# A change to a kernel

A Trainium2 kernel in raw Bass. Each change is traced through the code before it is run; then its result is given, and at the end why.

## The inputs

The reference program's inputs, by name, type and shape:

~~~text
x: float32 [6250, 256]
src: int32 [100000]
dst: int32 [100000]
edge_weight: float32 [100000]
L0_gnn_W0: float32 [256, 256]
L0_gnn_b0: float32 [256]
L0_gnn_g0: float32 [256]
L0_gnn_beta0: float32 [256]
L0_gnn_W1: float32 [256, 256]
L0_gnn_b1: float32 [256]
L0_gnn_g1: float32 [256]
L0_gnn_beta1: float32 [256]
L0_ffn_Wr: float32 [256, 8]
L0_ffn_br: float32 [8]
L0_ffn_ln_g: float32 [8, 256]
L0_ffn_ln_b: float32 [8, 256]
L0_ffn_W1: float32 [8, 256, 1024]
L0_ffn_b1: float32 [8, 1024]
L0_ffn_W2: float32 [8, 1024, 256]
L0_ffn_b2: float32 [8, 256]
L1_gnn_W_self: float32 [256, 256]
L1_gnn_b_self: float32 [256]
L1_gnn_W_msg: float32 [256, 256]
L1_gnn_b_msg: float32 [256]
L1_gnn_ln_gamma: float32 [256]
L1_gnn_ln_beta: float32 [256]
L1_ffn_attention_mask: float32 [8, 1, 1, 512]
L1_ffn_wr: float32 [256, 1]
L1_ffn_br: float32 [1]
L1_ffn_w1: float32 [256, 1024]
L1_ffn_b1: float32 [1024]
L1_ffn_w2: float32 [1024, 256]
L1_ffn_b2: float32 [256]
~~~

## The kernel

This version passes the check below. Parts that the changes do not touch are left out, as marked.

~~~python
from contextlib import ExitStack
import numpy as np
import concourse.bass as bass
from concourse import mybir
ALU = mybir.AluOpType
ACT = mybir.ActivationFunctionType
AX = mybir.AxisListType.X
F32 = mybir.dt.float32
BF16 = mybir.dt.bfloat16
F16 = mybir.dt.float16
U16 = mybir.dt.uint16
I32 = mybir.dt.int32
P = 128
N = 6250
D = 256
KB = D // P
H = 1024
HB = H // P
NT = -(-N // P)
LAST = N - (NT - 1) * P
E = 100000
EC = 784
EROWS = E // EC
ETAIL = E - EROWS * EC
EU = 8
GROUPS = 4
SU = GROUPS * EU
HALF, QUARTERS = 4, 4
NCH = -(-((E + NT * (P - 1)) // P) // SU) * SU
QW = NCH + SU
# ... lines 31 to 38 stand in the diff
LOW = 1 << LOWBITS
EX = 8
TOP = 2
FT = 256
MOE_TILES = (TOP * N + EX * (FT - 1)) // FT
KEEP = N // 2 - 1
MOD_TILES = -(-KEEP // FT)
EPS = 1e-5
# ... lines 47 to 54 stand in the diff
        self.eng, self.sem, self.n, self.base = eng, sem, 0, 0
    def done(self, ins):
        ins.then_inc(self.sem, 1)
        self.n += 1
    def settle(self, but=0):
        self.eng.wait_ge(self.sem, self.base + self.n - but)
    def link(self, ins):
        self.done(ins)
        self.settle()
    def enter(self, i, per):
        self.start, self.per, self.base = self.n, per, i * per
    def leave(self, iterations):
        assert self.n - self.start == self.per, (self.n - self.start, self.per)
        self.n, self.base = self.start + iterations * self.per, 0
def gate(eng, sem, value, passed):
    eng.wait_ge(sem, value)
    eng.sem_inc(passed, 1)
class PoolWait:
    def __init__(self, p, pool, sem):
        self.p, self.pool, self.sem = p, pool, sem
        p.nc.gpsimd.memset(p.idle[:], 0.0).then_inc(sem, 1)
        pool.wait_ge(sem, 1)
    def __call__(self, sem, value, before):
        self.pool.wait_ge(self.sem, before + 1)
        self.pool.wait_ge(sem, value)
# ... lines 80 to 85 left out
class Program:
    def __init__(self, nc, ctx):
        self.nc, self.ctx, self.names, self.stage = nc, ctx, 0, ""
    def sb(self, name, shape, dt=F32, ctx=None):
        return (ctx or self.ctx).enter_context(self.nc.sbuf_tensor(self.stage + name, shape, dt))
    def ps(self, name, shape, ctx):
        return ctx.enter_context(self.nc.psum_tensor(self.stage + name, shape, F32))
    def sem(self, name, ctx):
        return self.nc.alloc_semaphore(self.stage + name)
def sort_edges_and_normalize(p, io, dram):
    nc = p.nc
    with ExitStack() as ctx:
# ... lines 98 to 141 stand in the diff
            c.done(nc.gpsimd.memset(p.ident[:], 0.0))
            c.done(nc.gpsimd.memset(p.before[:], 1.0))
# ... lines 144 to 155 stand in the diff
            nc.gpsimd.affine_select(out=p.before[:], in_=p.before[:], compare_op=ALU.is_gt, fill=0.0, base=0,
# ... lines 157 to 164 stand in the diff
                act.dma_start(wload[:, k, :, :], weights[k].rearrange("(b p) d -> p b d", p=P)).then_inc(s_wload, 16)
            for k in range(4):
                for kb in range(KB):
# ... lines 168 to 198 stand in the diff
            sp.wait_ge(s_xpad, 1)
            sp.dma_start(xb[:, 0:NT - 1, :], tiles(io["x"], 0, NT - 1)).then_inc(s_x, 16)
            sp.dma_start(xb[0:LAST, NT - 1, :], rows(io["x"], NT - 1, LAST)).then_inc(s_x, 16)
            sp.wait_ge(s_zero, 1)
            zeros = 0
            for name in ("moe_in", "moe_out", "mod_in", "mod_out"):
                flat = dram[name].rearrange("(g r) d -> g (r d)", r=4)
                total = flat.shape[0]
                first = 0 if name.endswith("in") else total - P // 4
                for g in range(first, total, P):
                    n = min(P, total - g)
                    sp.dma_start(flat[g:g + n, :], zero[0:n, :]).then_inc(s_zero, 16)
                    zeros += 1
            send_steps(sp, norm.made(), dram["xn"], xb, s_xnout)
            sp.wait_ge(s_xnout, 16 * STEPS)
            small = 0
            with nc.allow_non_contiguous_dma("small parameters"):
                for dst, source in p.small:
                    sp.dma_start(dst, source).then_inc(s_small, 16)
                    small += 1
            sp.wait_ge(s_small, 16 * small)
            sp.wait_ge(s_zero, 1 + 16 * zeros)
        @block.tensor
        def _(pe):
            def place(slot, start=False, stop=False):
                for part in range(2):
                    for half in range(2):
                        mm = nc.tensor.matmul(placed[part][:, half, 0:NCH // 2],
                                              hot[:, slot, NCH + part * P:NCH + (part + 1) * P],
# ... lines 228 to 234 stand in the diff
                    n = k * KB + kb
                    if n >= 2:
                        pe.wait_ge(s_wcopied, n - 1)
                    for jb in range(KB):
# ... lines 239 to 267 stand in the diff
            nc.vector.memset(fill, NONE << KEYBITS).then_inc(s_fill, 1)
            nc.vector.memset(xb[:, NT - 1, :], 0.0).then_inc(s_xpad, 1)
            nc.vector.memset(zero, 0.0).then_inc(s_zero, 1)
# ... lines 271 to 362 stand in the diff
                    norm.take(flat(xb[:, bass.ds(U * i + u, 1), :]), U * i + u).then_inc(s_dve, 1)
            c.n += NT
# ... lines 365 to 370 stand in the diff
class RowNorm:
    def __init__(self, p, ctx):
        self.p = p
        tag = f"n{p.names}"
        p.names += 1
        self.stats = p.sb(tag + "stats", [P, NT, 6], F32, ctx)
        self.mean = p.sb(tag + "mean", [P, NT], F32, ctx)
        self.half = p.sb(tag + "half", [P, NT], F32, ctx)
# ... lines 379 to 384 left out
    def take(self, row, t):
        return self.p.nc.vector.bn_stats(self.stats[:, bass.ds(t, 1), :].rearrange("p a s -> p (a s)"), row)
    def finish(self, dve, c):
        v, st = self.p.nc.vector, self.stats
        c.done(v.tensor_tensor(self.mean[:], st[:, :, 1], st[:, :, 4], ALU.add))
        c.done(v.tensor_tensor(self.half[:], st[:, :, 1], st[:, :, 4], ALU.subtract))
        c.done(v.tensor_tensor(self.var[:], st[:, :, 2], st[:, :, 5], ALU.add))
        c.settle()
        c.done(v.tensor_scalar(self.mean[:], self.mean[:], 0.5, None, ALU.mult))
        c.done(v.tensor_tensor(self.half[:], self.half[:], self.half[:], ALU.mult))
        c.done(v.tensor_scalar(self.var[:], self.var[:], 4.0 / D, None, ALU.mult))
        c.settle()
        c.link(v.tensor_tensor(self.var[:], self.var[:], self.half[:], ALU.add))
        v.tensor_scalar(self.var[:], self.var[:], 0.25, None, ALU.mult).then_inc(self.s_var, 1)
# ... lines 399 to 401 left out
    def apply(self, dve, buf, out):
        v = self.p.nc.vector
        v.scalar_tensor_tensor(out=self.shift[:], in0=self.mean[:], scalar=-1.0, in1=self.rstd[:],
                               op0=ALU.mult, op1=ALU.mult).then_inc(self.s_shift, 1)
        with dve.Fori(0, STEPS) as i:
            for u in range(self.BY_DVE):
                t = bass.ds(U * i + u, 1)
                v.tensor_scalar(flat(out[:, t, :]), flat(buf[:, t, 0:D]), self.mean[:, t], self.rstd[:, t],
                                ALU.subtract, ALU.mult).then_inc(self.s_by_dve, 1)
    def apply_rest(self, act, buf, out):
        act.wait_ge(self.s_shift, 1)
        with act.Fori(0, STEPS) as i:
            for u in range(self.BY_DVE, U):
                t = bass.ds(U * i + u, 1)
                self.p.nc.scalar.activation(flat(out[:, t, :]), flat(buf[:, t, 0:D]), ACT.Identity,
                                            bias=self.shift[:, t], scale=self.rstd[:, t]).then_inc(self.s_by_act, 1)
    def made(self):
        return [(self.s_by_dve, self.BY_DVE), (self.s_by_act, U - self.BY_DVE)]
    def root(self, act):
        act.wait_ge(self.s_var, 1)
        self.p.nc.scalar.activation(self.rstd[:], self.var[:], ACT.Sqrt, bias=self.p.eps[:, 0:1]).then_inc(self.s_std, 1)
def flat(ap):
    return ap.rearrange("p a d -> p (a d)")
def send_steps(sp, made, dram, buf, sem):
    with sp.Fori(0, STEPS) as i:
        for counted, per in made:
            sp.wait_ge(counted, per * i + per)
        sp.dma_start(dram[bass.ds(P * U * i, P * U), :].rearrange("(t p) d -> p t d", p=P),
                     buf[:, bass.ds(U * i, U), 0:D]).then_inc(sem, 16)
class Binning:
    def __init__(self, p, ctx, bins, chunks):
# ... lines 433 to 435 left out
        self.count = p.sb(tag + "count", [P, bins], F32, ctx)
        self.start = p.sb(tag + "start", [P, bins], F32, ctx)
        self.total = p.sb(tag + "total", [P, 2 * bins + 2], F32, ctx)
        self.total_i = p.sb(tag + "total_i", [P, bins + 1], I32, ctx)
        self.full = p.sb(tag + "full", [P, bins + 1], F32, ctx)
        self.cum = p.sb(tag + "cum", [P, bins], F32, ctx)
        self.onesb = p.sb(tag + "onesb", [P, bins], F32, ctx)
        self.ended = p.sb(tag + "ended", [P, chunks], F32, ctx)
        self.ps = p.ps(tag + "ps", [P, 512], ctx)
        self.psrow = p.ps(tag + "psrow", [P, 1024], ctx)
        self.s_count = p.sem(tag + "s_count", ctx)
# ... lines 447 to 449 left out
        self.s_ended = p.sem(tag + "s_ended", ctx)
        self.s_row = p.sem(tag + "s_row", ctx)
    def products(self, pe, k, count, s_count):
        p, nc, B = self.p, self.p.nc, self.bins
        pe.wait_ge(s_count, k + 1)
        nc.tensor.matmul(self.ps[:, 0:B], p.before[:], self.count[:], start=True, stop=True)
        nc.tensor.matmul(self.ps[:, 64:64 + B], p.ones[:], self.count[:], start=True, stop=True)
        nc.tensor.matmul(self.ps[0:B, 128:129], self.count[:], p.ones[:, 0:1], start=True, stop=True).then_inc(self.s_sums, 1)
        pe.wait_ge(self.s_whole, k + 1)
        nc.tensor.matmul(self.ps[0:B, 192:193], p.upto[0:B, 0:B], self.full[0:B, B:B + 1],
                         start=True, stop=True).then_inc(self.s_cum, 1)
        pe.wait_ge(self.s_ended, k + 1)
        for a in range(0, self.chunks, 512):
            n = min(512, self.chunks - a)
            last = nc.tensor.matmul(self.psrow[0:1, a:a + n], p.ones[0:B, 0:1], self.ended[0:B, a:a + n],
                                    start=True, stop=True)
        last.then_inc(self.s_row, 1)
    def starts(self, dve, c, k, shift, chunk):
        p, nc, B = self.p, self.p.nc, self.bins
        c.done(nc.vector.memset(self.onesb[:], 1.0))
        c.done(nc.vector.memset(self.total[:], 0.0))
        c.settle()
        dve.wait_ge(self.s_sums, k + 1)
        c.done(nc.vector.tensor_copy(self.start[:], self.ps[:, 0:B]))
        c.done(nc.vector.tensor_scalar(self.total[:, 0:B], self.ps[:, 64:64 + B], float(chunk - 1), None, ALU.add))
        c.done(nc.vector.tensor_scalar(self.total[0:B, B:B + 1], self.ps[0:B, 128:129], float(chunk - 1), None, ALU.add))
        c.settle()
        c.link(nc.vector.tensor_copy(self.total_i[:], self.total[:, 0:B + 1]))
        c.link(nc.vector.tensor_single_scalar(self.total_i[:], self.total_i[:], shift, ALU.arith_shift_right))
        c.link(nc.vector.tensor_copy(self.full[:], self.total_i[:]))
        nc.vector.tensor_tensor_scan(self.cum[:], self.onesb[:], self.full[:, 0:B], 0.0,
                                     ALU.mult, ALU.add).then_inc(self.s_whole, 1)
        dve.wait_ge(self.s_whole, k + 1)
        c.link(nc.vector.tensor_tensor(self.cum[:], self.cum[:], self.full[:, 0:B], ALU.subtract))
        c.link(nc.vector.tensor_scalar(self.cum[:], self.cum[:], float(chunk), -1.0, ALU.mult, ALU.add))
        c.link(nc.vector.tensor_tensor(self.start[:], self.start[:], self.cum[:], ALU.add))
    def table(self, dve, c, k, row):
        p, nc, B, M = self.p, self.p.nc, self.bins, self.chunks
        dve.wait_ge(self.s_cum, k + 1)
        c.link(nc.vector.tensor_copy(self.total[0:B, B + 1:B + 2], self.ps[0:B, 192:193]))
        nc.vector.tensor_scalar(self.ended[0:B, :], p.chunk_no[0:B, 0:M], self.total[0:B, B + 1:B + 2], None,
                                ALU.is_ge).then_inc(self.s_ended, 1)
        dve.wait_ge(self.s_row, k + 1)
        c.link(nc.vector.tensor_scalar(row[0:1, 0:M], self.psrow[0:1, 0:M], float(B - 1), None, ALU.min))
def unpack_table(p, table, fields):
    nc = p.nc
    with ExitStack() as ctx:
        raw = p.sb(f"raw{fields}", [P, QW, fields], I32, ctx)
        loc_i = p.sb(f"loc_i{fields}", [P, QW], I32, ctx)
        s_raw, s_dve = p.sem("s_raw", ctx), p.sem("s_dve", ctx)
        block = ctx.enter_context(nc.Block())
        @block.sync
        def _(sp):
            sp.dma_start(raw[:], table.rearrange("(p q) a -> p q a", p=P)).then_inc(s_raw, 16)
# ... lines 504 to 516 left out
def sum_over_edges(p, source, order, weighted, own=None):
    nc = p.nc
    with ExitStack() as ctx:
        cols = D if weighted else D + 1
# ... lines 521 to 523 left out
        spare = p.sb("spare", [P, 4], F32, ctx)
# ... lines 525 to 559 left out
        def _(act):
            def fill(h, c0):
                nc.scalar.activation(row_slot[:, h * EU:(h + 1) * EU], p.edge_row[:, bass.ds(c0, EU)],
                                     ACT.Copy).then_inc(s_rows[h], 1)
# ... lines 564 to 596 left out
        def _(pe):
            pe.wait_ge(s_ready, 1)
            def step(i, owns):
                for k in range(PER):
# ... lines 601 to 604 left out
                    for j in range(HALF):
                        n = k * HALF + j
                        mm = nc.tensor.matmul(sums[k % 2][j], onehot[:, (k % QUARTERS) * HALF + j, :], got[:, n, :],
                                              start=True, stop=True)
                        q = n // (SU // 2)
                        if n % (SU // 2) == 3 and q < owns:
                            mm.then_inc(s_sum, 1)
                            pe.wait_ge(s_put, 2 * i + q + 1)
                            for kb in range(KB):
                                last = nc.tensor.transpose(ps_flip[q][:, kb * P:(kb + 1) * P],
# ... lines 615 to 627 left out
        def _(dve):
            def build(k, c, built):
                out = onehot[:, k * HALF:(k + 1) * HALF, :]
                number = p.iota[:].unsqueeze(1).to_broadcast([P, HALF, P])
                local = p.edge_local[:, bass.ds(c, HALF)].unsqueeze(2).to_broadcast([P, HALF, P])
                ins = nc.vector.tensor_tensor(out, number, local, ALU.is_equal)
                if weighted:
                    ins.then_inc(s_built, 1)
                    dve.wait_ge(s_built, built)
                    weight = p.edge_weight[:, bass.ds(c, HALF)].unsqueeze(2).to_broadcast([P, HALF, P])
# ... lines 638 to 664 left out
BANK = [0, 1, 2, 0, 1, 2, 3]
class Project:
    def __init__(self, p, ctx, rhs, cols, put, take, then):
        self.p, self.rhs, self.cols, self.put, self.take, self.then = p, rhs, cols, put, take, then
        n = len(rhs)
        self.slots = p.sb("pr_rows", [P, U, n, D], F32, ctx)
        self.flip = p.sb("pr_flip", [P, U, n * D], F32, ctx)
        self.spare = p.sb("pr_spare", [P, 6], F32, ctx)
# ... lines 673 to 711 left out
    def pe(self, pe):
        nc, n = self.p.nc, len(self.rhs)
        def flip(t, u):
            pe.wait_ge(self.s_put, n * t + n)
            pe.wait_ge(self.s_copied, t + 1)
            for k in range(n):
                for kb in range(KB):
                    last = nc.tensor.transpose(self.ps_flip[BANK[u]][:, (k * KB + kb) * P:(k * KB + kb + 1) * P],
# ... lines 720 to 723 left out
        def tile(t, u, more):
# ... lines 725 to 728 left out
            for k in range(n):
                for kb in range(KB):
                    last = nc.tensor.matmul(self.ps_out[BANK[u]][:, 0:self.cols],
# ... lines 732 to 743 left out
class Scatter:
    def __init__(self, p, ctx, table, addr, fields):
        self.p, self.table, self.source, self.fields = p, table, addr, fields
        self.addr = p.sb("sc_addr", [P, SSTEP], I32, ctx)
        self.rec = p.sb("sc_rec", [P, SSTEP, len(fields)], I32, ctx)
# ... lines 749 to 751 left out
    def run(self, pool, parts):
# ... lines 753 to 755 left out
        def fill(h, step):
            slots, columns = slice(h * SE, (h + 1) * SE), bass.ds(SSTEP * step + h * SE, SE)
# ... lines 758 to 768 left out
        for n, (first, end, gate) in enumerate(parts):
# ... lines 770 to 788 left out
def gnn_dense(p, wk, mean_of_edges, row_bias, gamma, beta, func, residual, copy, scatters):
    nc, v = p.nc, p.nc.vector
    with ExitStack() as ctx:
        deg = p.sb("g_deg", [P, NT], F32, ctx)
        norm, norm2 = RowNorm(p, ctx), RowNorm(p, ctx)
# ... lines 794 to 808 left out
        s_dve, s_scaled, s_active = s("s_dve"), s("s_scaled"), s("s_active")
# ... lines 810 to 989 left out
        row = p.sb("d_row", [P, U, D], F32, ctx)
        slot = p.sb("d_slot", [P, U, TOP], I32, ctx)
        s = lambda name: p.sem("d_" + name, ctx)
        s_idle, s_start = s("s_idle"), s("s_start")
        s_full = [s(f"s_full{u}") for u in range(U)]
# ... lines 995 to 1029 left out
        slot = p.sb("c_slot", [P, U, TOP], I32, ctx)
        s = lambda name: p.sem("c_" + name, ctx)
        s_idle, s_dve, s_sent = s("s_idle"), s("s_dve"), s("s_sent")
# ... lines 1033 to 1142 left out
            def load(t, k):
                sp.dma_start(xin[:, k, :, :], at(x_dram, t)).then_inc(s_x[k], 16)
                if experts:
                    e = expert(sp, t)
                    sp.dma_start(w1[:, k, :, :], W1[bass.ds(e, 1)].rearrange("a (b p) h -> (a p) b h", p=P)).then_inc(s_w[k], 16)
                    sp.dma_start(w2[:, k, :, :], W2[bass.ds(e, 1)].rearrange("a (b p) d -> (a p) b d", p=P)).then_inc(s_w[k], 16)
# ... lines 1149 to 1242 left out
        weight = p.share[:, 0, :]
# ... lines 1244 to 1365 left out
        p.ident, p.before, p.upto, p.ones, p.iota = (p.sb(n, [P, P]) for n in ("ident", "before", "upto", "ones", "iota"))
        p.chunk_no, p.part_no, p.node_no = p.sb("chunk_no", [P, NCH]), p.sb("part_no", [P, 1]), p.sb("node_no", [P, NT])
        p.eps, p.idle = p.sb("eps", [P, 1]), p.sb("idle", [1, 2])
        p.acc, p.xb = p.sb("acc", [P, NT, D + 1]), p.sb("xb", [P, NT, D])
        p.edge_row, p.edge_local, p.edge_weight = p.sb("edge_row", [P, QW], I32), p.sb("edge_local", [P, QW]), p.sb("edge_weight", [P, QW])
# ... lines 1371 to 1379 left out
        p.tile_of = [p.sb(f"tile_of{k}", [1, NCH], I32) for k in range(2)]
        p.norm_in, p.norm_out = RowNorm(p, ctx), RowNorm(p, ctx)
        p.table1 = dram["table1"]
        p.small = [(p.Wr[:], io["L0_ffn_Wr"].rearrange("(b p) e -> p b e", p=P)),
                   (p.br[:], io["L0_ffn_br"].partition_broadcast(P)),
                   (p.mod_br[:], io["L1_ffn_br"].partition_broadcast(P)),
                   (p.mod_wr[:], io["L1_ffn_wr"].rearrange("(b p) e -> p b e", p=P)),
                   (p.mod_b1[:], columns(io["L1_ffn_b1"]))]
# ... lines 1388 to 1392 left out
        for name, row in row_params.items():
# ... lines 1394 to 1425 left out
    arrays, io = {}, {}
# ... lines 1427 to 1429 left out
        io[name] = nc.dram_tensor(f"in_{name}", a.shape, mybir.dt.from_np(a.dtype), kind="ExternalInput").ap()
# ... lines 1431 to 1434 left out
~~~

## The check

Each version is built for the chip and then run in the instruction-level simulator with its race detector on. The run must end, and the outputs must be finite and agree with the reference within bounds. A version can fail by a data race, a semaphore race, a deadlock, NaN or inf, wrong values, a read of memory that it has not written, or a refusal by the build. The simulator fills memory that was never written with NaN and refuses most reads of bytes that still belong to an earlier tile.

## Change 1, to the kernel above

~~~diff
--- before.py
+++ after.py
@@ -31,8 +31,10 @@
 SE = 7
 SGROUPS = 7
 SSTEP = SGROUPS * SE
-PARTS = ((0, 98), (98, 441), (441, EC))
-SENT = PARTS[-1][0]
+SENT = 392
+PLACED = EC - SENT
+MID = EC // 2
+EVEN = EROWS // 16 * 16
 KEYBITS = 13
 NONE = P
 LOWBITS = 9
@@ -47,8 +49,8 @@
 ROUNDS, WAYS = 4, 15
 U = 7
 STEPS = NT // U
-PLACED = (EC - SENT) // NT
-assert PLACED * NT == EC - SENT and SENT % SSTEP == 0
+TWICE = 64 + NT
+assert PLACED == MID and PLACED % U == 0 and SENT % SSTEP == 0
 assert STEPS * U == NT and EC % SSTEP == 0 and MOE_TILES % 2 == 0
 class Chain:
     def __init__(self, eng, sem):
@@ -98,44 +100,63 @@
         key = [p.sb(f"key{k}", [P, EC], I32, ctx) for k in range(2)]
         weight = p.weight1
         win_i = p.sb("win_i", [P, EC], I32, ctx)
-        win = p.sb("win", [P, EC], BF16, ctx)
-        mask = p.sb("mask", [P, 3, EC], BF16, ctx)
-        ones_row = p.sb("ones_row", [P, EC], BF16, ctx)
+        win = p.sb("win", [P, EC], F16, ctx)
+        mask = p.sb("mask", [P, U, EC], F16, ctx)
+        ones_row = p.sb("ones_row", [P, MID], F16, ctx)
         pos = p.sb("pos", [P, EC], F32, ctx)
         pos_i = p.sb("pos_i", [P, EC], I32, ctx)
         lane = p.sb("lane", [P, EC], I32, ctx)
         local = p.sb("local_sh", [P, EC], I32, ctx)
         addr = [p.sb("addr0", [P, EC], I32, ctx), p.addr1]
         rec = [p.sb("rec0", [P, EC], I32, ctx), p.rec1]
-        count = p.sb("count", [P, NT], F32, ctx)
+        running, base_i = pos_i[:].bitcast(F32), lane
+        before = p.sb("before16", [P, P], F16, ctx)
+        before_twice = p.sb("before_twice", [NT, TWICE], F32, ctx)
+        strip = p.sb("strip", [P, NT - 1 + TWICE], F16, ctx)
+        chosen = p.sb("chosen", [TWICE, NT], F16, ctx)
+        total = p.sb("total", [P, 4], F32, ctx)
+        total_i = p.sb("total_i", [P, 1], I32, ctx)
+        full, start, ended_at = (total[:, k:k + 1] for k in range(1, 4))
         room = p.acc[:].rearrange("p t d -> p (t d)")
         fill = room[:, 0:2 * QW].bitcast(I32)
         zero = room[:, 2 * QW:2 * QW + 4 * D]
         wload = room[:, 2 * QW + 4 * D:2 * QW + 4 * D + 4 * KB * D].rearrange("p (k b d) -> p k b d", k=4, b=KB)
         xb = p.xb
         norm = RowNorm(p, ctx)
-        spare = p.sb("spare", [P, PLACED], F32, ctx)
+        spare = p.sb("spare", [P, 2 * U + 1], F32, ctx)
         used = 2 * QW + 4 * D + 4 * KB * D
-        rank = room[:, used:used + 2 * EC].rearrange("p (b c) -> p b c", b=2)
-        used += 2 * EC
-        hot = room[:, used:used + PLACED * (NCH + 3 * P) // 2].bitcast(F16).rearrange("p (b c) -> p b c", b=PLACED)
-        edge_col, edge_lane = (p.edge_weight[:, k * (EC - SENT):(k + 1) * (EC - SENT)] for k in range(2))
-        edge_high, edge_low = (p.edge_row[:, k * (EC - SENT):(k + 1) * (EC - SENT)].bitcast(F32) for k in range(2))
+        hot = room[:, used:used + U * (NCH + 3 * P) // 2].bitcast(F16).rearrange("p (b c) -> p b c", b=U)
+        used += U * (NCH + 3 * P) // 2
+        base = room[:, used:used + EC // 2].bitcast(F16)
+        used += EC // 2
+        ended = room[0:NT, used:used + NCH]
+        edge_col, edge_lane = (p.edge_weight[:, k * PLACED:(k + 1) * PLACED] for k in range(2))
+        edge_high, edge_low = (p.edge_row[:, k * PLACED:(k + 1) * PLACED].bitcast(F32) for k in range(2))
         numbers = p.edge_local[:, 0:NCH // 2].bitcast(F16)
         placed = [p.ps(f"placed{k}", [P, 2, 512], ctx) for k in range(2)]
-        b = Binning(p, ctx, NT, NCH)
-        psw = [p.ps("psw", [P, 512], ctx), b.psrow[:, 512:1024]]
+        counted = p.ps("counted", [P, 2, 512], ctx)
+        small = p.ps("small", [P, 512], ctx)
+        psw = [p.ps("psw", [P, 512], ctx), counted[:, 1, :]]
+        row = counted[:].rearrange("p a c -> p (a c)")
         s = lambda name: p.sem(name, ctx)
         s_const, s_keys0, s_keys1, s_keyfill = s("s_const"), s("s_keys0"), s("s_keys1"), s("s_keyfill")
-        s_dve, s_pe, s_addr, s_fill, s_prefill = s("s_dve"), s("s_pe"), s("s_addr"), s("s_fill"), s("s_prefill")
+        s_dve, s_addr, s_fill, s_prefill = s("s_dve"), s("s_addr"), s("s_fill"), s("s_prefill")
         s_zero, s_xpad, s_x, s_xnout = s("s_zero"), s("s_xpad"), s("s_x"), s("s_xnout")
         scatter = Scatter(p, ctx, dram["table0"], addr[0], [rec[0]])
         s_wload, s_wT, s_wcopied = s("s_wload"), s("s_wT"), s("s_wcopied")
         s_pool, s_small = s("s_pool"), s("s_small")
         s_lane, s_scaled, s_hot, s_placed, s_whole = (
             s("s_lane"), s("s_scaled"), s("s_hot"), s("s_placed"), s("s_whole"))
+        s_seen, s_tools, s_mask, s_counted, s_full, s_excl, s_base, s_again, s_rank, s_pos, s_ended, s_row = (
+            s(n) for n in ("s_seen", "s_tools", "s_mask", "s_counted", "s_full", "s_excl", "s_base", "s_again", "s_rank",
+                           "s_pos", "s_ended", "s_row"))
         block = ctx.enter_context(nc.Block())
         weights = [io["L0_gnn_W0"], io["L0_gnn_W1"], io["L1_gnn_W_self"], io["L1_gnn_W_msg"]]
+        bank = [placed[k // 2][:, k % 2, 0:MID] for k in range(4)]
+        pair = [t[:, :, 0:MID] for t in (placed[0], placed[1], counted)]
+        runs = [(0, 0, SENT, bank, (0, 1, 2, 0, 1, 2, 3)), (0, SENT, EC, bank, (0, 1, 2, 0, 1, 2, 3)),
+                (1, 0, EC, pair, (0, 1, 2, 0, 1, 2, 1))]
+        AHEAD = 2
         @block.gpsimd
         def _(pool):
             c = Chain(pool, s_pool)
@@ -144,12 +165,6 @@
             c.done(nc.gpsimd.memset(p.upto[:], 1.0))
             c.done(nc.gpsimd.iota(p.iota[:], [[1, P]], base=0, channel_multiplier=0,
                                   allow_small_or_imprecise_dtypes=True))
-            c.done(nc.gpsimd.iota(p.chunk_no[:], [[1, NCH]], base=0, channel_multiplier=0,
-                                  allow_small_or_imprecise_dtypes=True))
-            c.done(nc.gpsimd.iota(p.part_no[:], [[0, 1]], base=0, channel_multiplier=1,
-                                  allow_small_or_imprecise_dtypes=True))
-            c.done(nc.gpsimd.iota(p.node_no[:], [[P, NT]], base=0, channel_multiplier=1,
-                                  allow_small_or_imprecise_dtypes=True))
             c.settle()
             nc.gpsimd.affine_select(out=p.ident[:], in_=p.ident[:], compare_op=ALU.not_equal, fill=1.0, base=0,
                                     pattern=[[-1, P]], channel_multiplier=1).then_inc(s_const, 1)
@@ -157,8 +172,14 @@
                                     pattern=[[1, P]], channel_multiplier=-1).then_inc(s_const, 1)
             nc.gpsimd.affine_select(out=p.upto[:], in_=p.upto[:], compare_op=ALU.is_ge, fill=0.0, base=0,
                                     pattern=[[1, P]], channel_multiplier=-1).then_inc(s_const, 1)
+            nc.gpsimd.iota(p.chunk_no[:], [[1, NCH]], base=0, channel_multiplier=0,
+                           allow_small_or_imprecise_dtypes=True).then_inc(s_const, 1)
+            nc.gpsimd.iota(p.part_no[:], [[0, 1]], base=0, channel_multiplier=1,
+                           allow_small_or_imprecise_dtypes=True).then_inc(s_const, 1)
+            nc.gpsimd.iota(p.node_no[:], [[P, NT]], base=0, channel_multiplier=1,
+                           allow_small_or_imprecise_dtypes=True).then_inc(s_const, 1)
             pool.wait_ge(s_prefill, 32)
-            scatter.run(pool, [(first // SSTEP, end // SSTEP, (s_addr, n + 1)) for n, (first, end) in enumerate(PARTS[:-1])])
+            scatter.run(pool, [(0, SENT // SSTEP, (s_addr, 1))])
         @block.scalar
         def _(act):
             for k in range(4):
@@ -168,31 +189,32 @@
                     n = k * KB + kb
                     act.wait_ge(s_wT, n + 1)
                     nc.scalar.activation(p.wT[:, k, kb, :], psw[n % 2][:, 0:D], ACT.Copy).then_inc(s_wcopied, 1)
-            with act.Fori(0, STEPS) as i:
-                for u in range(U):
-                    for j in range(PLACED):
-                        n = PLACED * (U * i + u) + j
-                        act.wait_ge(s_lane, n + 1)
-                        for part, value in enumerate((edge_high, edge_low)):
-                            nc.scalar.activation(hot[:, j, NCH + part * P:NCH + (part + 1) * P],
-                                                 hot[:, j, NCH + 2 * P:NCH + 3 * P], ACT.Copy,
-                                                 scale=value[:, bass.ds(n, 1)]).then_inc(s_scaled, 1)
-            act.wait_ge(s_placed, PLACED + EC - SENT + 2)
+            norm.root(act)
+            norm.apply_rest(act, xb, xb)
+            with act.Fori(0, PLACED // U) as i:
+                for j in range(U):
+                    n = U * i + j
+                    act.wait_ge(s_lane, n + 1)
+                    for part, value in enumerate((edge_high, edge_low)):
+                        nc.scalar.activation(hot[:, j, NCH + part * P:NCH + (part + 1) * P],
+                                             hot[:, j, NCH + 2 * P:NCH + 3 * P], ACT.Copy,
+                                             scale=value[:, bass.ds(n, 1)]).then_inc(s_scaled, 1)
+            act.wait_ge(s_placed, U + PLACED + 2)
             nc.scalar.activation(p.edge_local[:, 0:NCH].rearrange("p (b c) -> p b c", b=2),
                                  placed[0][:, :, 0:NCH // 2], ACT.Copy, scale=float(LOW)).then_inc(s_whole, 1)
-            norm.root(act)
-            norm.apply_rest(act, xb, xb)
         @block.sync
         def _(sp):
+            def load(out, source, sem):
+                for a, b in ((0, EVEN), (EVEN, EROWS)):
+                    sp.dma_start(out[a:b, :], source[a * EC:b * EC].rearrange("(p c) -> p c", c=EC)).then_inc(sem, 16)
+                sp.dma_start(out[EROWS:EROWS + 1, 0:ETAIL],
+                             source[EROWS * EC:E].rearrange("(a c) -> a c", a=1)).then_inc(sem, 16)
+            sp.wait_ge(s_keyfill, 1)
+            load(key[0], io["src"], s_keys0)
             sp.wait_ge(s_keyfill, 2)
-            for k, (name, sem) in enumerate((("src", s_keys0), ("dst", s_keys1))):
-                sp.dma_start(key[k][0:EROWS, :], io[name][0:EROWS * EC].rearrange("(p c) -> p c", c=EC)).then_inc(sem, 16)
-                sp.dma_start(key[k][EROWS:EROWS + 1, 0:ETAIL],
-                             io[name][EROWS * EC:E].rearrange("(a c) -> a c", a=1)).then_inc(sem, 16)
+            load(key[1], io["dst"], s_keys1)
             sp.wait_ge(s_keyfill, 3)
-            sp.dma_start(weight[0:EROWS, :], io["edge_weight"][0:EROWS * EC].rearrange("(p c) -> p c", c=EC)).then_inc(s_keys1, 16)
-            sp.dma_start(weight[EROWS:EROWS + 1, 0:ETAIL],
-                         io["edge_weight"][EROWS * EC:E].rearrange("(a c) -> a c", a=1)).then_inc(s_keys1, 16)
+            load(weight, io["edge_weight"], s_keys1)
             sp.wait_ge(s_fill, 1)
             sp.dma_start(dram["table0"].rearrange("(p q) a -> p (q a)", p=P), fill[:, 0:QW]).then_inc(s_prefill, 16)
             sp.dma_start(dram["table1"].rearrange("(p q) a -> p (q a)", p=P), fill[:, :]).then_inc(s_prefill, 16)
@@ -228,7 +250,39 @@
                                               hot[:, slot, half * (NCH // 2):(half + 1) * (NCH // 2)],
                                               start=start, stop=stop)
                 return mm
-            pe.wait_ge(s_const, 3)
+            def count(k):
+                for t in range(NT):
+                    pe.wait_ge(s_mask, NT * k + t + 1)
+                    for half in range(2):
+                        mm = nc.tensor.matmul(counted[0:TWICE, half, 0:MID], strip[:, NT - 1 - t:NT - 1 - t + TWICE],
+                                              mask[:, t % U, half * MID:(half + 1) * MID],
+                                              start=(t == 0), stop=(t == NT - 1))
+                    mm.then_inc(s_counted, 1)
+                pe.wait_ge(s_full, k + 1)
+                nc.tensor.matmul(small[0:TWICE, 0:1], before_twice[:], full[0:NT, :], start=True,
+                                 stop=True).then_inc(s_excl, 1)
+            def rank(r):
+                k, first, end, slots, order = runs[r]
+                pe.wait_ge(s_base, k + 1)
+                for t in range(NT):
+                    pe.wait_ge(s_again, (NT + AHEAD) * r + t + 1)
+                    same = [v for v in range(t) if order[v % U] == order[t % U]]
+                    if same:
+                        pe.wait_ge(s_pos, 1 + NT * r + same[-1] + 1)
+                    slot = slots[order[t % U]]
+                    for n, out in enumerate([slot] if end - first == MID else [slot[:, 0, :], slot[:, 1, :]]):
+                        cols = slice(first + n * MID, first + (n + 1) * MID)
+                        nc.tensor.matmul(out, before[:], mask[:, t % U, cols], start=True, stop=False)
+                        mm = nc.tensor.matmul(out, chosen[:, t:t + 1].to_broadcast([TWICE, P]), base[0:TWICE, cols],
+                                              start=False, stop=True)
+                    mm.then_inc(s_rank, 1)
+            def tiles_of(k):
+                pe.wait_ge(s_ended, k + 1)
+                for a in range(0, NCH, 512):
+                    n = min(512, NCH - a)
+                    last = nc.tensor.matmul(row[0:1, a:a + n], p.ones[0:NT, 0:1], ended[:, a:a + n], start=True, stop=True)
+                last.then_inc(s_row, 1)
+            pe.wait_ge(s_const, 1)
             pe.wait_ge(s_wload, 64)
             for k in range(4):
                 for kb in range(KB):
@@ -239,29 +293,98 @@
                         last = nc.tensor.transpose(psw[n % 2][:, jb * P:(jb + 1) * P],
                                                    wload[:, k, jb, kb * P:(kb + 1) * P], p.ident[:])
                     last.then_inc(s_wT, 1)
+            pe.wait_ge(s_wcopied, 4 * KB)
+            pe.wait_ge(s_tools, 1)
+            count(0)
+            rank(0)
+            rank(1)
+            tiles_of(0)
+            count(1)
+            rank(2)
+            tiles_of(1)
+            pe.wait_ge(s_pos, 1 + NT * len(runs))
             pe.wait_ge(s_hot, 1)
             place(0, start=True).then_inc(s_placed, 1)
-            pe.wait_ge(s_wcopied, 4 * KB)
-            for k in range(2):
-                b.products(pe, k, count, b.s_count)
-            with pe.Fori(0, STEPS) as i:
-                for u in range(U):
-                    for j in range(PLACED):
-                        pe.wait_ge(s_hot, PLACED * (U * i + u) + j + 2)
-                        pe.wait_ge(s_scaled, 2 * (PLACED * (U * i + u) + j) + 2)
-                        place(j).then_inc(s_placed, 1)
-            pe.wait_ge(s_hot, EC - SENT + 2)
+            with pe.Fori(0, PLACED // U) as i:
+                for j in range(U):
+                    pe.wait_ge(s_hot, U * i + j + 2)
+                    pe.wait_ge(s_scaled, 2 * (U * i + j) + 2)
+                    place(j).then_inc(s_placed, 1)
+            pe.wait_ge(s_hot, PLACED + 2)
             place(0, stop=True).then_inc(s_placed, 1)
         @block.vector
         def _(dve):
             c = Chain(dve, s_dve)
-            def spread(n, slot):
-                dve.wait_ge(s_placed, n + 2)
-                at = bass.ds(n, 1)
-                nc.vector.tensor_scalar(hot[:, slot, NCH + 2 * P:NCH + 3 * P], numbers[:, 0:P], edge_lane[:, at], None,
-                                        ALU.is_equal).then_inc(s_lane, 1)
-                nc.vector.tensor_scalar(hot[:, slot, 0:NCH], numbers, edge_col[:, at], None,
-                                        ALU.is_equal).then_inc(s_hot, 1)
+            M = TWICE
+            def count(k):
+                with dve.Fori(0, STEPS) as i:
+                    for u in range(U):
+                        t = U * i + u
+                        dve.wait_ge(s_counted, NT * k + t + 1)
+                        nc.vector.tensor_scalar(mask[:, u, :], win[:], p.iota[:, bass.ds(t, 1)], None,
+                                                ALU.is_equal).then_inc(s_mask, 1)
+                dve.wait_ge(s_counted, U + NT * (k + 1))
+                for half in range(2):
+                    cols = slice(half * MID, (half + 1) * MID)
+                    c.link(nc.vector.tensor_tensor_scan(running[0:M, cols], ones_row[0:M, :], counted[0:M, half, 0:MID],
+                                                        running[0:M, MID - 1:MID] if half else 0.0, ALU.mult, ALU.add))
+                c.link(nc.vector.tensor_scalar(total[0:M, 0:1], running[0:M, EC - 1:EC], float(P - 1), None, ALU.add))
+                c.link(nc.vector.tensor_copy(total_i[0:M, :], total[0:M, 0:1]))
+                c.link(nc.vector.tensor_single_scalar(total_i[0:M, :], total_i[0:M, :], 7, ALU.arith_shift_right))
+                nc.vector.tensor_copy(full[0:M, :], total_i[0:M, :]).then_inc(s_full, 1)
+                c.done(nc.vector.tensor_tensor(running[0:M, :].rearrange("p (a c) -> p a c", a=2),
+                                               running[0:M, :].rearrange("p (a c) -> p a c", a=2),
+                                               counted[0:M, :, 0:MID], ALU.subtract))
+                dve.wait_ge(s_excl, k + 1)
+                c.done(nc.vector.tensor_scalar(start[0:M, :], small[0:M, 0:1], float(P), None, ALU.mult))
+                c.done(nc.vector.tensor_tensor(ended_at[0:NT, :], small[0:NT, 0:1], full[0:NT, :], ALU.add))
+                c.settle()
+                c.link(nc.vector.tensor_scalar(base_i[0:M, :], running[0:M, :], start[0:M, :], None, ALU.add))
+                c.done(nc.vector.tensor_single_scalar(base_i[0:NT, :], base_i[0:NT, :], LOW - 1, ALU.bitwise_and))
+                c.link(nc.vector.tensor_single_scalar(base_i[M - NT:M, :], base_i[M - NT:M, :], LOWBITS,
+                                                      ALU.arith_shift_right))
+                nc.vector.tensor_copy(base[0:M, :], base_i[0:M, :]).then_inc(s_base, 1)
+                dve.wait_ge(s_base, k + 1)
+            def rank(r):
+                k, first, end, slots, order = runs[r]
+                def make(t, u):
+                    nc.vector.tensor_scalar(mask[:, u, first:end], win[:, first:end], p.iota[:, bass.ds(t, 1)], None,
+                                            ALU.is_equal).then_inc(s_again, 1)
+                dve.wait_ge(s_pos, 1 + NT * r)
+                if r > 0:
+                    dve.wait_ge(s_again, (NT + AHEAD) * r)
+                for t in range(AHEAD):
+                    make(t, t)
+                with dve.Fori(0, STEPS) as i:
+                    for u in range(U):
+                        t = U * i + u
+                        dve.wait_ge(s_rank, NT * r + t + 1)
+                        make(t + AHEAD, (u + AHEAD) % U)
+                        gate(dve, s_pos, NT * r + t + 1, s_seen)
+                        out, hit = pos[:, first:end], mask[:, u, first:end].bitcast(U16)
+                        if end - first > MID:
+                            out, hit = (x.rearrange("p (a c) -> p a c", a=2) for x in (out, hit))
+                        nc.vector.copy_predicated(out, hit, slots[order[u]]).then_inc(s_pos, 1)
+                dve.wait_ge(s_pos, 1 + NT * (r + 1))
+            def places(part):
+                c.link(nc.vector.tensor_copy(pos_i[:, part], pos[:, part]))
+                c.done(nc.vector.tensor_single_scalar(lane[:, part], pos_i[:, part], P - 1, ALU.bitwise_and))
+                c.link(nc.vector.tensor_single_scalar(win_i[:, part], pos_i[:, part], 7, ALU.arith_shift_right))
+            def address(k, part):
+                nc.vector.scalar_tensor_tensor(out=addr[k][:, part], in0=lane[:, part], scalar=float(QW),
+                                               in1=win_i[:, part], op0=ALU.mult, op1=ALU.add).then_inc(s_addr, 1)
+            def tiles_of(k):
+                nc.vector.tensor_scalar(ended, p.chunk_no[0:NT, :], ended_at[0:NT, :], None,
+                                        ALU.is_ge).then_inc(s_ended, 1)
+                dve.wait_ge(s_row, k + 1)
+                c.link(nc.vector.tensor_scalar(p.tile_of[k][0:1, :], row[0:1, 0:NCH], float(NT - 1), None, ALU.min))
+            def tile_numbers(k):
+                c.done(nc.vector.tensor_single_scalar(win_i[:], key[k][:], 7, ALU.arith_shift_right))
+                c.done(nc.vector.tensor_scalar(local[:], key[k][:], P - 1, KEYBITS, ALU.bitwise_and,
+                                               ALU.logical_shift_left))
+                c.settle()
+                c.link(nc.vector.tensor_copy(win[:], win_i[:]))
+                c.link(nc.vector.tensor_scalar(pos[:], win[:], float(NT), float(1 << 24), ALU.is_ge, ALU.mult))
             for k in range(2):
                 nc.vector.memset(key[k][:], (NT + 14) * P).then_inc(s_keyfill, 1)
             nc.vector.memset(weight[:], 0.0).then_inc(s_keyfill, 1)
@@ -271,92 +394,51 @@
             c.done(nc.vector.memset(p.ones[:], 1.0))
             c.done(nc.vector.memset(p.eps[:], EPS))
             c.done(nc.vector.memset(ones_row[:], 1.0))
-            dve.wait_ge(s_keys0, 32)
-            dve.wait_ge(s_keys1, 64)
+            c.done(nc.vector.memset(strip[:], 0.0))
+            c.done(nc.vector.memset(chosen[:], 0.0))
+            c.done(nc.vector.memset(before_twice[:], 0.0))
+            c.settle()
+            for k in (NT - 1, M - 1):
+                c.done(nc.vector.memset(strip[:, k:k + 1], 1.0))
+            for k in range(U):
+                nc.vector.memset(spare[:, k:k + 1], 0.0).then_inc(s_counted, 1)
+                nc.vector.memset(spare[:, U + k:U + k + 1], 0.0).then_inc(s_placed, 1)
+            nc.vector.memset(spare[:, 2 * U:2 * U + 1], 0.0).then_inc(s_pos, 1)
             dve.wait_ge(s_const, 3)
-            c.done(nc.vector.tensor_copy(numbers, p.chunk_no[:]))
-            c.done(nc.vector.memset(p.edge_local[:, NCH:], 0.0))
-            nc.vector.memset(hot, 0.0).then_inc(s_hot, 1)
-            dve.wait_ge(s_hot, 1)
-            for k in range(PLACED):
-                nc.vector.memset(spare[:, k:k + 1], 0.0).then_inc(s_placed, 1)
-            for k in range(2):
-                mine, other = key[k], key[1 - k]
-                c.done(nc.vector.tensor_single_scalar(win_i[:], mine[:], 7, ALU.arith_shift_right))
-                c.done(nc.vector.tensor_scalar(local[:], mine[:], P - 1, KEYBITS, ALU.bitwise_and,
-                                               ALU.logical_shift_left))
-                c.done(nc.vector.memset(pos[:], 0.0))
-                c.settle()
-                c.done(nc.vector.tensor_copy(win[:], win_i[:]))
-                c.link(nc.vector.tensor_tensor(rec[k][:], local[:], other[:], ALU.bitwise_or))
-                with dve.Fori(0, STEPS) as i:
-                    c.enter(i, U)
-                    for u in range(U):
-                        tile = bass.ds(U * i + u, 1)
-                        if u > 1:
-                            c.settle(but=1)
-                        elif u == 0:
-                            c.settle()
-                        c.done(nc.vector.tensor_scalar(mask[:, u % 2, :], win[:], p.iota[:, tile], None, ALU.is_equal,
-                                                       ALU.add, accum_out=count[:, tile]))
-                c.leave(STEPS)
-                c.settle()
-                nc.vector.tensor_copy(b.count[:], count[:]).then_inc(b.s_count, 1)
-                b.starts(dve, c, k, 7, P)
-                if k == 1:
-                    b.table(dve, c, k, p.tile_of[k])
-                    dve.wait_ge(s_placed, PLACED + 1)
-                for first, end in PARTS if k == 0 else ((0, EC),):
-                    part = slice(first, end)
-                    with dve.Fori(0, STEPS) as i:
-                        c.enter(i, 4 * U)
-                        def make_mask(u):
-                            c.done(nc.vector.tensor_scalar(mask[:, u % 3, part], win[:, part],
-                                                           p.iota[:, bass.ds(U * i + u, 1)], None, ALU.is_equal))
-                        make_mask(0)
-                        for u in range(U):
-                            start = b.start[:, bass.ds(U * i + u, 1)]
-                            c.settle(but=2 * (u > 0))
-                            c.done(nc.vector.tensor_tensor_scan(rank[:, u % 2, part], ones_row[:, part],
-                                                                mask[:, u % 3, part], start, ALU.mult, ALU.add))
-                            if k == 1:
-                                for j in range(PLACED // 2):
-                                    spread(PLACED * (U * i + u) + j, j)
-                            if u + 1 < U:
-                                make_mask(u + 1)
-                            c.settle(but=(u + 1 < U))
-                            c.done(nc.vector.tensor_scalar(start, rank[:, u % 2, end - 1:end], 0.0, None, ALU.add))
-                            c.done(nc.vector.copy_predicated(pos[:, part], mask[:, u % 3, part].bitcast(U16),
-                                                             rank[:, u % 2, part]))
-                            if k == 1:
-                                for j in range(PLACED // 2, PLACED):
-                                    spread(PLACED * (U * i + u) + j, j)
-                        c.settle()
-                    c.leave(STEPS)
-                    c.link(nc.vector.tensor_scalar(rank[:, 0, part], win[:, part], float(NT), float(1 << 24), ALU.is_ge,
-                                                   ALU.mult))
-                    c.link(nc.vector.tensor_tensor(pos[:, part], pos[:, part], rank[:, 0, part], ALU.add))
-                    c.link(nc.vector.tensor_copy(pos_i[:, part], pos[:, part]))
-                    c.done(nc.vector.tensor_single_scalar(lane[:, part], pos_i[:, part], P - 1, ALU.bitwise_and))
-                    c.link(nc.vector.tensor_single_scalar(win_i[:, part], pos_i[:, part], 7, ALU.arith_shift_right))
-                    if k == 0 and first == SENT:
-                        c.done(nc.vector.tensor_copy(edge_lane, lane[:, part]))
-                        c.done(nc.vector.tensor_copy(edge_col, win_i[:, part]))
-                        c.link(nc.vector.tensor_single_scalar(pos_i[:, part], rec[0][:, part], LOWBITS,
-                                                              ALU.arith_shift_right))
-                        c.done(nc.vector.tensor_single_scalar(lane[:, part], rec[0][:, part], LOW - 1, ALU.bitwise_and))
-                        c.link(nc.vector.tensor_scalar(edge_high, pos_i[:, part], -float(NONE << (KEYBITS - LOWBITS)),
-                                                       None, ALU.add))
-                        nc.vector.tensor_copy(edge_low, lane[:, part]).then_inc(s_addr, 1)
-                    else:
-                        nc.vector.scalar_tensor_tensor(out=addr[k][:, part], in0=lane[:, part], scalar=float(QW),
-                                                       in1=win_i[:, part], op0=ALU.mult,
-                                                       op1=ALU.add).then_inc(s_addr, 1)
-                    dve.wait_ge(s_addr, len(PARTS) + 1 if k else PARTS.index((first, end)) + 1)
-                if k == 0:
-                    b.table(dve, c, k, p.tile_of[k])
-            dve.wait_ge(s_placed, PLACED + EC - SENT + 1)
-            nc.vector.memset(hot[:, 0, :], 0.0).then_inc(s_hot, 1)
+            c.done(nc.vector.tensor_copy(before[:], p.before[:]))
+            for a in (0, M - NT):
+                c.done(nc.vector.tensor_copy(before_twice[:, a:a + NT], p.before[0:NT, 0:NT]))
+            c.done(nc.vector.tensor_copy(chosen[0:NT, :], p.ident[0:NT, 0:NT]))
+            c.done(nc.vector.tensor_scalar(chosen[M - NT:M, :], p.ident[M - NT:M, M - NT:M], float(LOW), None, ALU.mult))
+            c.settle()
+            nc.vector.memset(spare[:, 0:1], 0.0).then_inc(s_tools, 1)
+            dve.wait_ge(s_keys0, 48)
+            tile_numbers(0)
+            count(0)
+            dve.wait_ge(s_keys1, 96)
+            c.link(nc.vector.tensor_tensor(rec[0][:], local[:], key[1][:], ALU.bitwise_or))
+            rank(0)
+            part = slice(0, SENT)
+            places(part)
+            address(0, part)
+            rank(1)
+            part = slice(SENT, EC)
+            places(part)
+            c.done(nc.vector.tensor_copy(edge_lane, lane[:, part]))
+            c.done(nc.vector.tensor_copy(edge_col, win_i[:, part]))
+            c.link(nc.vector.tensor_single_scalar(pos_i[:, part], rec[0][:, part], LOWBITS, ALU.arith_shift_right))
+            c.done(nc.vector.tensor_single_scalar(lane[:, part], rec[0][:, part], LOW - 1, ALU.bitwise_and))
+            c.done(nc.vector.tensor_scalar(edge_high, pos_i[:, part], -float(NONE << (KEYBITS - LOWBITS)), None, ALU.add))
+            c.settle()
+            c.link(nc.vector.tensor_copy(edge_low, lane[:, part]))
+            tiles_of(0)
+            tile_numbers(1)
+            c.link(nc.vector.tensor_tensor(rec[1][:], local[:], key[0][:], ALU.bitwise_or))
+            count(1)
+            rank(2)
+            places(slice(0, EC))
+            address(1, slice(0, EC))
+            tiles_of(1)
             dve.wait_ge(s_x, 32)
             with dve.Fori(0, STEPS) as i:
                 for u in range(U):
@@ -365,6 +447,24 @@
             c.settle()
             norm.finish(dve, c)
             norm.apply(dve, xb, xb)
+            dve.wait_ge(s_const, 6)
+            c.done(nc.vector.tensor_copy(numbers, p.chunk_no[:]))
+            c.done(nc.vector.memset(p.edge_local[:, NCH:], 0.0))
+            nc.vector.memset(hot, 0.0).then_inc(s_hot, 1)
+            dve.wait_ge(s_hot, 1)
+            c.settle()
+            dve.wait_ge(s_placed, U + 1)
+            with dve.Fori(0, PLACED // U) as i:
+                for j in range(U):
+                    n = U * i + j
+                    dve.wait_ge(s_placed, n + 2)
+                    at = bass.ds(n, 1)
+                    nc.vector.tensor_scalar(hot[:, j, NCH + 2 * P:NCH + 3 * P], numbers[:, 0:P], edge_lane[:, at], None,
+                                            ALU.is_equal).then_inc(s_lane, 1)
+                    nc.vector.tensor_scalar(hot[:, j, 0:NCH], numbers, edge_col[:, at], None,
+                                            ALU.is_equal).then_inc(s_hot, 1)
+            dve.wait_ge(s_placed, U + PLACED + 1)
+            nc.vector.memset(hot[:, 0, :], 0.0).then_inc(s_hot, 1)
             dve.wait_ge(s_whole, 1)
             whole = p.edge_local[:, 0:NCH].rearrange("p (b c) -> p b c", b=2)
             nc.vector.tensor_tensor(whole, whole, placed[1][:, :, 0:NCH // 2], ALU.add).then_inc(s_whole, 1)
~~~

### Trace

1. Hunks, in order.
 - Constants: `PARTS` goes. `SENT = 392`, `PLACED = 392`, `MID = 392`, `EVEN = 112`, `TWICE = 113`.
 - Setup: `win`/`mask` become F16 (`mask` has 7 slots). New tiles are `before16`, `before_twice`, `strip`, `chosen`, `total`, `total_i`. `base` and `ended` are carved from `p.acc`. `Binning` leaves this stage; PSUM is `placed` x2, `counted`, `small`, `psw`. New semaphores run from `s_seen` to `s_row`.
 - Pool: the iotas of `p.chunk_no`, `p.part_no`, `p.node_no` move behind the three `affine_select`s, each adding to `s_const` (6 in all). One scatter part remains.
 - ACT: normalisation goes before the scaling loop.
 - SP: `load` issues three DMAs per array.
 - PE: `count`, `rank`, `tiles_of`, then the placing loop.
 - DVE: the same phases, then normalisation, then `dve.wait_ge(s_const, 6)` and the spreading.

2. Sizes. NT = 49, E = 100000, NCH = 832, QW = 864. PSUM: `placed` takes 2 x 2 banks, `counted` 2, `small` 1, `psw` 1, which is 8 of 8. Room in `p.acc`: 1728 + 1024 + 2048 + 4256 + 392 + 832 = 10280 of 12593 fp32 columns. `edge_col` and `edge_lane` use 784 of 864. `mask` grows by 6272 B, while `Binning`'s tiles (about 4.9 KB), `count` and half of `ones_row` leave. Growth is small and the SBUF total cannot be formed from the printed lines.

3. Loads. EROWS = 127, so rows 0:112, 112:127 and a 432-element tail give 3 DMAs, 48 on `s_keys0`. `dst` and `weight` give 96 on `s_keys1`. `dve.wait_ge(s_keys0, 48)` and `dve.wait_ge(s_keys1, 96)` are full counts. Each load follows its memset through `s_keyfill` 1, 2, 3. Closed.

4. Counting. `strip` has ones in columns 48 and 112; the window for t begins at 48-t, so rows t and 64+t are chosen (t=0: 0 and 64; t=48: 48 and 112). Rows 49..63 count zero. `s_counted` starts with 7 DVE increments. At t=0 DVE waits 1; at t=7 it waits 8, i.e. PE's tile 0 has finished with slot 0; after t=48 it waits `U + NT` = 56, all tiles done. PE waits `s_mask` t+1. For k=1 the values shift by 49. No cycle.

5. Are the base values exact? `base` rows 0..48 hold pos & 511, rows 64..112 hold pos >> 9 (at most 207), weighted by `chosen` = 512. All are exact in F16, and the products add in fp32. Rows 49..63 of `before_twice`'s output are 0 and `chosen` is 0 there, so they are finite. The two accumulating matmuls start with `start=True` in a bank of their own; the Trainium skill's PSUM page makes that start clear the whole bank's bits, and no second group is open there. Closed.

6. Ranking. `s_pos` starts at 1. At r=0, t=0: make(0), make(1), wait `s_rank` 1, make(2), gate `s_pos` 1, copy. At t=7 slot order[0]=0 was last used by t=3; PE waits `s_pos` 1+3+1 = 5, the copy of tile 3. make(9) goes into slot 2, last held by tile 2; `s_rank` 8 and the earlier gate (`s_pos` ≥ 7) cover both of its readers. At t=48, make(50) reads `p.iota` column 50, in range. The next run waits `s_again` 51r. PE's wait is 51r+t+1, consistent. `copy_predicated` has one PSUM input and its 2-byte mask matches the former bitcast width. For r=2 the two-bank slots in `order` (0,1,2,0,1,2,1) follow the same waits. No deadlock.

7. Moved iota: who orders `p.chunk_no` before its first read? The write is now
 `nc.gpsimd.iota(p.chunk_no[:], [[1, NCH]], ...).then_inc(s_const, 1)`, the fourth increment of `s_const`.
 DVE's first wait is `dve.wait_ge(s_const, 3)`, which covers `ident`, `before` and `upto`. It is one short of this iota.
 `numbers` reads `p.chunk_no` behind `dve.wait_ge(s_const, 6)`, which is enough. But `tiles_of(0)` comes far earlier in the DVE program:
 `nc.vector.tensor_scalar(ended, p.chunk_no[0:NT, :], ended_at[0:NT, :], None, ALU.is_ge)`.
 Before the change the iota lay before Pool's `c.settle()`, so the first `s_const` increment already implied it. That protection is gone.

8. Could another path order it? DVE's waits between `s_const` 3 and `tiles_of(0)` are `s_keys0`, `s_counted`, `s_excl`, `s_base`, `s_keys1`, `s_pos`, `s_again`, `s_rank` and its own `s_dve`. Their incrementers are SP's DMAs, PE and DVE. PE's only wait on Pool is `pe.wait_ge(s_const, 1)`, weaker still. SP's loads wait on `s_keyfill`, set by DVE. ACT's copies wait on `s_wT` from PE. Pool's later work waits on `s_prefill` and `s_addr`, but nothing on DVE's path waits on Pool in return. `tiles_of` waits `s_row` after the read, and only on PE. So no chain carries the fourth increment to DVE.

9. Does the long delay help? The iota will very probably be finished in simulated time, so the values would be right and no NaN read is expected. That is timing only: the Trainium skill's architecture page says the engines run in parallel and synchronize only through semaphores. A Pool write of SBUF and a Vector read of the same bytes with no wait is a data race. `tiles_of(1)` has the same hole.

10. Remaining places. `p.part_no` and `p.node_no` are not read by DVE in this block. Normalisation: ACT's `norm.root` waits `s_var`, DVE reaches `finish` without needing ACT's placing loop, and SP's `send_steps` waits on both halves; no cycle in the printed lines, with `RowNorm`'s lines 399-401 left out. Placing: 7 starting increments plus the start matmul give `U + 1` = 8; at n=7 DVE waits 9, the place of n=0; the last place brings 8+392 = 400 = `U + PLACED + 1`, and the stop gives 401, ACT's value. `row` overlays `counted`: PE writes it only after `s_ended`, after DVE's subtraction had settled, and DVE links its read before `count(1)`. These close.

11. Weighing. The arithmetic, bank plan and semaphore counts hold. The fault is the unordered pair, Pool's iota of `p.chunk_no` against DVE's `tiles_of(0)`, missing on every schedule because no wait above 3 on `s_const` precedes it. The values would likely be right, so the race detector is what should stop the run. The forecast is a data race.

Verdict before the run: it fails with a data race (chance of passing: 6 in 100).

### Result

The version failed with a data race.

~~~text
RaceCondition: Single-core race (core 0)
READ(chunk_no) without proper synchronization with prior op WRITE(chunk_no) which is Pool instruction #13, but this READ is only synchronized with Pool instructions through #12.
Prior Instruction I-62 :  PL Iota out=[dt.float32@chunk_no_set:[[832, 128], [1, 832]]] pattern=[[1, 832]] base=0 channel_multiplier=0  update:S[sort_s_const]++1
Current Instruction I-2392 : DVE TensorScalarPtr wait:S[sort_s_dve]>=41 out=[dt.float32@acc_set+9448:[[12593, 49], [1, 832]]] in=[dt.float32@chunk_no_set:[[832, 49], [1, 832]], dt.float32@sort_total_set+3:[[4, 49], [1, 1]]] op0=AluOpType.is_ge reverse0=False op1=AluOpType.bypass reverse1=False apply_transpose=False is_tensor_scalar_addr=False is_scalar_tensor_tensor=False is_tensor_tensor_scan=False negate_second_output=False  update:S[sort_s_ended]++1
~~~

## Trying a fix

Step 7 found this fault. The message's WRITE is Pool instruction #13, the `p.chunk_no` iota and fourth increment of `s_const`; the READ is the `ended` comparison in `tiles_of(0)`. `dve.wait_ge(s_const, 3)` reaches only #12. Waiting for 4 there covers both `tiles_of` calls.

~~~diff
--- before.py
+++ after.py
@@ -405,5 +405,5 @@
                 nc.vector.memset(spare[:, U + k:U + k + 1], 0.0).then_inc(s_placed, 1)
             nc.vector.memset(spare[:, 2 * U:2 * U + 1], 0.0).then_inc(s_pos, 1)
-            dve.wait_ge(s_const, 3)
+            dve.wait_ge(s_const, 4)
             c.done(nc.vector.tensor_copy(before[:], p.before[:]))
             for a in (0, M - NT):
~~~

The fourth increment comes from the iota itself, so both reads of `p.chunk_no` in `tiles_of` follow its completion. Pool reaches that iota before it waits on `s_prefill`, so the higher count adds no cycle. Nothing is allocated. `p.part_no` and `p.node_no` have no printed reader before the wait for 6. The remaining risk is a fault later in the Vector program, in `count(1)`, `rank(2)` or the placing loop, whose printed counts close. Chance of passing: 86 in 100.

The patched version passed the check.

The patched version passed. The run confirms that a wait for 4 orders both `tiles_of` reads; it was not run on a chip. The patch cures the fault. The wait stands earlier than the reads need: the Vector setup copies, which read only `p.before` and `p.ident`, now also wait for the iota. A wait at the top of `tiles_of`, before the `ended` comparison, would mend it nearer the read. The later wait for 6 still guards `numbers`.

## Why change 1 failed

The rule is that a wait on a shared semaphore protects a read only if it cannot pass before the producer has completed: its value must count the producer's own increment, or one that is ordered after the producer's completion. It comes from the message and the order of the `s_const` increments. In the passing kernel the iota preceded Pool's `c.settle()`, before any `s_const` increment, so a wait for 3 covered it.

On a chip the pair is equally unordered, since the Trainium skill's architecture page says engines synchronize only through semaphores. The iota has a long head start, so whether a run would ever read stale bytes is unclear (not run).

The trace in hindsight. The forecast of a data race was right. Steps 7 and 8 decided it and hold: the first found the short wait, and the second ruled out other chains.

The recounts hold: 10280 of 12593 columns, 113 rows, `s_pos` 5 at t=7, 400 and 401 on `s_placed`.

The result settles the open SBUF total of step 2, because the failing and the patched version were both built. The patched version bears out steps 4, 6 and 10 in the simulator. Step 9's second hole, `tiles_of(1)`, is closed by the same raised wait. Its remark that the iota would "very probably" be finished was a guess about timing. Step 10 rested in part on left-out lines of `RowNorm`, as it stated.

To carry over. When a change moves a producer behind later increments of a shared semaphore, recount for every reader, in the consumer's program order, whether the value already waited for, or another chain of waits, covers the producer's new place; a larger wait further down protects nothing above it.
